# A change to a kernel

A Trainium2 kernel in raw Bass. Each change is traced through the code before it is run; then its result is given, and at the end why.

## The inputs

From the reference program:

~~~python
kernel_name = 'mk_flamingo_gated_d2_seqx_r4_cf8d42'
~~~

The reference program's inputs, by name, type and shape:

~~~text
x: float32 [16, 112, 256]
ctx_1024: float32 [16, 375, 256]
mask_BxS2_bk0: bool [16, 375]
g_xattn: float32 [2]
g_ffn: float32 [2]
L0_xattn_kv_gate: float32 []
L0_xattn_gamma_media: float32 [256]
L0_xattn_beta_media: float32 [256]
L0_xattn_gamma_lat: float32 [256]
L0_xattn_beta_lat: float32 [256]
L0_xattn_Wq: float32 [256, 512]
L0_xattn_Wk: float32 [256, 512]
L0_xattn_Wv: float32 [256, 512]
L0_xattn_Wout: float32 [512, 256]
L0_ffn_gate_w: float32 [8, 256]
L0_ffn_w1: float32 [8, 512, 256]
L0_ffn_w2: float32 [8, 256, 512]
L0_ffn_w3: float32 [8, 512, 256]
L1_xattn_g1: float32 [256]
L1_xattn_b1: float32 [256]
L1_xattn_g2: float32 [256]
L1_xattn_b2: float32 [256]
L1_xattn_Wq: float32 [256, 1024]
L1_xattn_Wkv: float32 [256, 2048]
L1_xattn_Wout: float32 [1024, 256]
L1_ffn_w1: float32 [1024, 256]
L1_ffn_conv_w: float32 [1024, 1, 3]
L1_ffn_conv_b: float32 [1024]
L1_ffn_w2: float32 [256, 1024]
~~~

## The kernel

This version passes the check below. Parts that the changes do not touch are left out, as marked.

~~~python
from contextlib import ExitStack
import concourse.bass as bass
from concourse import mybir
F32 = mybir.dt.float32
F16 = mybir.dt.float16
BF16 = mybir.dt.bfloat16
U8 = mybir.dt.uint8
I32 = mybir.dt.int32
ALU = mybir.AluOpType
ACT = mybir.ActivationFunctionType
AX = mybir.AxisListType
NSEQ, TOK, DIM = 16, 112, 256
CTX = 375
# ... lines 14 to 18 left out
EXPERTS, EB = 8, 4
FB = 8
CHUNK = 512
WSCALE = 64.0
# ... lines 23 to 29 left out
L0_CHUNKS, MOE_CHUNKS, L1_CHUNKS = 8, 6, 16
L0_Q, L0_K, L0_V, L0_O = 0, 2, 4, 6
L1_Q, L1_K, L1_V, L1_O = 8, 12, 16, 20
RES_CHUNKS = L0_CHUNKS + L1_CHUNKS
L1_AT = L0_CHUNKS + EXPERTS * MOE_CHUNKS
UP_WORDS, DOWN_WORDS = 4 * 2 * CHUNK, 2 * 2 * CHUNK
V_GAMMA, V_BETA, V_GLAT, V_BLAT = 0, 2, 4, 6
V_CONVW, V_CONVB = 16, 16 + 3 * FB
NVEC = V_CONVB + FB
V_GATED = NVEC
A_STEPS = 4 * NSEQ
PAIRS = A_STEPS + 8 * NSEQ
FIRST_STEP, LAST_STEP = -9, PAIRS + 21
PT_BUFS = 5
BATCHES = ((0, 6), (6, 16))
# ... lines 45 to 51 stand in the diff
    return 0 if j < A_STEPS else 1
def seq_of(j):
    return j // 4 if j < A_STEPS else (j - A_STEPS) // 8
# ... lines 55 to 67 left out
def tile(b, i):
    return i + (TILES[0] if b else 0)
def micro(j):
    found = [None, None, None]
    for b in range(2):
        i = j - first_tile_step(b)
        if 0 <= i < TILES[b]:
            found[0], found[2] = ("up", b, i, 0), ("up", b, i, 1)
        if 0 <= i - 1 < TILES[b]:
            found[1] = ("down", b, i - 1)
    return found
def slack(g):
    return 0 if g in (BATCHES[0][1] - 1, BATCHES[1][1] - 1) else 1
def combine_step(n):
    return start_b(n) - (6 if n in (BATCHES[0][0], BATCHES[1][0]) else 7)
# ... lines 83 to 95 stand in the diff
    return max(4 * n + at, first)
# ... lines 97 to 103 stand in the diff
    for g in range(PAIRS // 4):
        if j == 4 * g + 6 + slack(g):
            tasks.append(("o_turn", g))
        if j == 4 * g + 7 + slack(g):
            tasks.append(("o_proj", g))
# ... lines 109 to 115 stand in the diff
            tasks.append(("route", b))
    if j == WSUM_STEP:
        tasks.append(("wsum", 0))
    return tasks
# ... lines 120 to 125 stand in the diff
            tasks.append(("p_turn", n, 1))
        if j == 4 * n - 6:
            tasks.append(("p_lat", n))
        if j == start_b(n) - 5:
            tasks.append(("b_lat", n))
# ... lines 131 to 151 stand in the diff
def ordinals():
    x0, x1 = [], []
    for j in range(FIRST_STEP, LAST_STEP + 1):
        if is_pair(j + 2):
            x0.append(("q", j + 2))
        for t in early(j):
            (x0 if t[0] in X0_TASKS else x1).append(t)
        found = micro(j)
        x0 += [m[:3] for m in found[:2] if m and m[0] == "down"]
        for t in late(j):
            (x0 if t[0] in X0_TASKS else x1).append(t)
    return {t: i + 1 for i, t in enumerate(x0)}, {t: i + 1 for i, t in enumerate(x1)}
X0_AT, X1_AT = ordinals()
# ... lines 165 to 167 left out
def ring_uses():
    uses = []
    for j in range(FIRST_STEP, LAST_STEP + 1):
        m = micro(j)
        if is_pair(j + 2):
            uses.append(("k", j + 2))
        if m[0]:
            uses.append(m[0])
        if is_pair(j):
            uses.append(("v", j))
        if m[2]:
            uses.append(m[2])
# ... lines 180 to 182 left out
def build(nc, x_in, ctx_in, mask_in, weights_in, ffn_in, vectors_in, router_in, gates_in, out):
    with ExitStack() as stack:
# ... lines 185 to 188 left out
        def sem(name):
            return stack.enter_context(nc.semaphore(name))
# ... lines 191 to 211 left out
        before = sb("earlier_token", [128, 128], F16)
# ... lines 213 to 225 left out
        X = sb("x", [TOK, NSEQ, DIM])
# ... lines 227 to 235 left out
        mask8 = sb("mask_bytes", [TOK, CTX], U8)
# ... lines 237 to 252 left out
        xr = sb("moe_rows", [128, XR_SLOTS, 2 * DIM], F16)
# ... lines 254 to 261 left out
        ids = [sb(f"tile_experts_{b}", [1, TILES[b]], I32) for b in range(2)]
        nb_max = max(b - a for a, b in BATCHES)
        each8 = nb_max * EXPERTS
        rt = {name: spare[0][0:TOK, each8 * i:each8 * (i + 1)].rearrange("p (n e) -> p n e", e=EXPERTS)
              for i, name in enumerate(("one1", "one2", "keep1", "keep2", "exp1", "exp2", "t1", "t2"))}
        sel = spare[0][0:TOK, 8 * each8:8 * each8 + each8 // 2].bitcast(F16).rearrange("p (n e) -> p n e", e=EXPERTS)
        rv = sb("route_scalars", [TOK, 4, nb_max])
        cnt = sb("route_counts", [128, 4, EXPERTS])
        cmp_ = spare[0][:, 720:720 + max(TILES) * EXPERTS].rearrange("p (t e) -> p t e", e=EXPERTS)
        tex = spare[0][:, 960:960 + max(TILES)]
        late0, late1 = raw[:, 0], raw[:, 1]
        ctx_flat = ctxb[:].rearrange("p a t d -> p (a t d)")
        hacts = [flat[:, 0:FB * TOK].rearrange("p (b t) -> p b t", b=FB) for flat in (late0, ctx_flat)]
        hpads = [late0[:, 896 + 456 * j:896 + 456 * (j + 1)].rearrange("p (b t) -> p b t", b=4)
                 for j in range(2)]
        q2T = ctx_flat[:, 896:896 + 448].bitcast(F16).rearrange("p (k t) -> p k t", k=FB)
        rate = late0[:, 1808:1808 + TOK]
        rate2 = ctx_flat[:, 1344:1344 + TOK]
        fs = late0[0:TOK, 1920:1928]
        xnf = late1[0:TOK, 0:DIM]
        xqh = late1[0:TOK, 256:256 + DIM // 2].bitcast(F16)
        xqT = late1[:, 384:384 + TOK].bitcast(F16).rearrange("p (k t) -> p k t", k=KB)
        side = late1[:, 1024:1024 + 4 * TOK].rearrange("p (m t) -> p m t", m=4)
        yg = late1[0:TOK, 512:512 + 2 * DIM].rearrange("p (a d) -> p a d", a=2)
# ... lines 286 to 288 left out
        bX1h = bX1[:].bitcast(F16)
        pool_own = sem("pool_own")
# ... lines 291 to 302 stand in the diff
        stats_ready = {s: sem(f"stats_ready_{s}") for s in "PBMF"}
        rstd_ready = {s: sem(f"rstd_ready_{s}") for s in "PBMF"}
# ... lines 305 to 320 left out
        x1_filled, x1_drained = sem("x1_filled"), sem("x1_drained")
# ... lines 322 to 333 left out
        conv_begun, conv_done, ffn_tanh, ffn_act = (
            sem("conv_begun"), sem("conv_done"), sem("ffn_tanh"), sem("ffn_act"))
        conv_last, q2_last = sem("conv_last"), sem("q2_last")
        rate_ready, q2_ready, out_ready, stored = (
            sem("rate_ready"), sem("q2_ready"), sem("out_ready"), sem("stored"))
        def w(chunk, part, col, n):
            at = (2 * chunk + part) * CHUNK + col
            return W[:, at:at + n]
        def expert_half(c, part):
            e, i = c // MOE_CHUNKS, c % MOE_CHUNKS
            if i < 4:
                return eup[:, e % 2, (2 * i + part) * CHUNK:(2 * i + part + 1) * CHUNK]
            return edown[:, e % 2, (2 * i - 8 + part) * CHUNK:(2 * i - 7 + part) * CHUNK]
        def expert_raw(c):
            e, i = c // MOE_CHUNKS, c % MOE_CHUNKS
            return raw[:, e % 2, i * CHUNK:(i + 1) * CHUNK]
        def raw4(i):
            return raw[:, (i // 4) % 2, (i % 4) * CHUNK:(i % 4 + 1) * CHUNK]
        def bank(*use):
            return bR[RING_AT[use] % RING]
        def layer_chunks(j):
            if j < A_STEPS:
                return L0_Q, L0_K, L0_V, 1
            half = (j - A_STEPS) // 4 % 2
            return L1_Q + half, L1_K + half, L1_V + half, 2
# ... lines 359 to 367 left out
        def _(sp):
            sp.dma_start(ctxb[0:CP, 0], ctx_in[0].rearrange("(t p) d -> p t d", p=CP)).then_inc(ctx_loaded[0], 16)
            sp.dma_start(X[:, 0], x_in[0]).then_inc(x_loaded[0], 16)
# ... lines 371 to 387 stand in the diff
            def load_rows(b, i):
                t = tile(b, i)
                if i == 0:
                    sp.wait_ge(scattered[b], 16 * len(scatters(b)))
                if t >= 2:
                    sp.wait_ge(up_ready, 2 * (t - 2) + 2)
                sp.dma_start_transpose(xT[:, t % 2], xs[b][128 * i:128 * i + 128, :])\
                    .then_inc(xt_loaded[t % 2], 16)
            def load_expert(b, i, part):
                t = tile(b, i)
                if i == 0 and part == 0:
                    sp.wait_ge(slots_ready, b + 1)
                    sp.wait_ge(ex_stored[0], 32 * 4)
                    sp.wait_ge(ex_stored[1], 32 * 4)
                e = sp.value_load(ids[b][0:1, i:i + 1], min_val=0, max_val=EXPERTS - 1)
                if part == 0:
                    if t >= 2:
                        sp.wait_ge(up_ready, 2 * (t - 2) + 2)
                    sp.dma_start(eup[:, t % 2], up_dram[e]).then_inc(up_loaded[t % 2], 16)
                else:
                    if t >= 2:
                        sp.wait_ge(x0_filled, X0_AT[("down",) + ((b, i - 2) if i >= 2 else (0, TILES[0] - 2 + i))])
                    sp.dma_start(edown[:, t % 2], down_dram[e]).then_inc(down_loaded[t % 2], 16)
            def store_result(b, i):
                t = tile(b, i)
                sp.wait_ge(x0_drained, X0_AT[("down", b, i)])
                sp.dma_start(ys[b][128 * i:128 * i + 128, :], yo[:, t % 2]).then_inc(y_stored[t % 2], 16)
            def turn_probs(u):
                if u >= PT_BUFS:
                    sp.wait_ge(values_summed, u - PT_BUFS + 1)
                else:
                    sp.wait_ge(zeros_set, 1)
                sp.wait_ge(probs_split, u + 1)
                sp.dma_start_transpose(PT[u % PT_BUFS][:, 0:8 * TOK].rearrange("p (j q) -> p j q", j=8),
# ... lines 422 to 427 stand in the diff
                    if j == start_b(n) - 6:
                        load_mask(1, n)
                for b in range(2):
# ... lines 431 to 436 left out
                    if 0 <= i + 1 < TILES[b]:
                        load_rows(b, i + 1)
                    if 2 <= i + 1 < TILES[b]:
                        load_expert(b, i + 1, 0)
                    if 2 <= i < TILES[b]:
                        load_expert(b, i, 1)
                for n in range(NSEQ):
                    if j == f_step(n, "store"):
                        sp.wait_ge(out_ready, n + 1)
                        sp.dma_start(out[n], X[:, n]).then_inc(stored, 16)
# ... lines 447 to 449 left out
                for b in range(2):
                    i = j - first_tile_step(b)
                    if 0 <= i - 1 < TILES[b]:
                        store_result(b, i - 1)
            sp.wait_ge(stored, 16 * NSEQ)
        @block.gpsimd
        def _(pool):
# ... lines 457 to 488 left out
            def rstd(stage, n, cols):
# ... lines 490 to 495 left out
            def split_context(n, kb, layer):
                pool.wait_ge(x1_drained, X1_AT[("p_turn", n, kb)])
                if n == 0 and kb == 0:
                    pool.wait_ge(vectors_loaded, 48)
                c = 8 * layer + kb
                after(pool.tensor_scalar(aff[:, 0:CTX], rawT[:, kb], vec[:, c + V_GAMMA:c + V_GAMMA + 1],
                                         vec[:, c + V_BETA:c + V_BETA + 1], ALU.mult, ALU.add))
                pool.wait_ge(ctx_hi[layer], 2 * n + kb + 1)
                pool.tensor_tensor(kv[layer][:, n % 2, kb, 1, TOK:KEYS], aff[:, 0:CTX],
                                   kv[layer][:, n % 2, kb, 0, TOK:KEYS], ALU.subtract)\
                    .then_inc(ctx_lo[layer], 1)
                pool.wait_ge(ctx_lo[layer], 2 * n + kb + 1)
            def split_latents(layer, n):
                pool.wait_ge(x1_drained, X1_AT[("bp"[layer == 0] + "_lat", n)])
# ... lines 510 to 516 left out
                for i, (_, _, c) in enumerate(places):
                    for kb in range(KB):
                        scale, shift = latent_vec(c, kb)
# ... lines 520 to 531 left out
                pool.wait_ge(mask_loaded, 16 * (layer * NSEQ + n + 1))
                pool.tensor_scalar(mask[:, n % 2, TOK:KEYS], mask8[:], a, b, ALU.mult, ALU.add)\
                    .then_inc(kv_ready[layer], 1)
            def split_row(n):
                pool.wait_ge(row_hi, n + 1)
                slot = n % XR_SLOTS
                pool.tensor_tensor(xr[0:TOK, slot, DIM:2 * DIM], xnm[:], xr[0:TOK, slot, 0:DIM],
# ... lines 539 to 543 left out
            def split_hidden(b, i, half):
                t = tile(b, i)
                h = 2 * t + half
                f = act[:, h % 2].rearrange("p (m t) -> p m t", m=2)
                if t >= 2:
                    pool.wait_ge(x0_filled, X0_AT[("down",) + ((b, i - 2) if i >= 2 else (0, TILES[0] - 2 + i))])
                pool.wait_ge(gated, h + 1)
                after(pool.tensor_copy(aT[:, t % 2, 0, 2 * half:2 * half + 2], f))
                pool.tensor_tensor(aT[:, t % 2, 1, 2 * half:2 * half + 2], f,
                                   aT[:, t % 2, 0, 2 * half:2 * half + 2], ALU.subtract).then_inc(act_split, 1)
# ... lines 554 to 560 stand in the diff
                    xr[0:TOK, n % XR_SLOTS], None).then_inc(scattered[b], 16)
            def gather(n):
                b = batch_of(n)
                if n == 0:
                    pool.wait_ge(l1_split, L1_CHUNKS)
                if n == BATCHES[b][0]:
                    last = tile(b, TILES[b] - 1)
# ... lines 568 to 573 left out
                        yg[:, k], None, ys[b],
                        bass.IndirectOffsetOnAxis(ap=idx[:, k, n:n + 1], axis=0)).then_inc(gathered, 16)
# ... lines 576 to 582 stand in the diff
                    after(pool.tensor_tensor(side, hpads[j][:, :, tap:tap + TOK], w_tap, ALU.mult))
                    last = pool.tensor_tensor(hacts[n % 2][:, 4 * j:4 * j + 4, :], hacts[n % 2][:, 4 * j:4 * j + 4, :],
# ... lines 585 to 587 left out
                last.then_inc(conv_done, 1)
            def f_scale(n, j):
                h = hacts[n % 2][:, 4 * j:4 * j + 4, :]
                pool.wait_ge(x1_drained, X1_AT[("f_rate", n)])
                after(pool.tensor_tensor(h, h, rate2.rearrange("p (o t) -> p o t", o=1).to_broadcast([128, 4, TOK]),
# ... lines 593 to 599 stand in the diff
                for n in range(NSEQ):
                    if j == p_step(n, -8, -10):
                        rstd("P", n, CT + 1)
                    if j == 4 * n + 8 + slack(n):
                        rstd("M", n, 1)
                    if j == start_b(n) - 5:
                        rstd("B", n, 1)
                    if j == f_step(n, "rstd"):
                        rstd("F", n, 1)
                for t in early(j - 1):
                    if t[0] == "m_turn":
                        split_row(t[1])
                m = micro(j - 1)[2]
                if m:
# ... lines 614 to 619 stand in the diff
                    split_latents(0, 0)
                    split_context(0, 0, 1)
                    split_context(0, 1, 1)
                if (j + 3) % 4 == 0 and 0 < (j + 3) // 4 < NSEQ:
                    split_latents(0, (j + 3) // 4)
                for t in late(j - 2):
                    if t[0] == "p_turn" and t[1]:
                        split_context(t[1], t[2], 1)
                    if t[0] == "b_lat":
# ... lines 629 to 648 stand in the diff
                    first = SCATTERS[b] * (j - routed(b) - 3)
                    for n, k in scatters(b)[max(first, 0):max(first + SCATTERS[b], 0)]:
# ... lines 651 to 654 left out
        @block.scalar
        def _(act_e):
# ... lines 657 to 662 stand in the diff
            act_e.activation(tgate[:], gates[:, 0:4], ACT.Tanh).then_inc(gates_ready, 1)
            def load_context(n):
                if n >= 2:
                    act_e.wait_ge(x1_filled, X1_AT[("p_turn", n - 2, 1)])
                act_e.dma_start(ctxb[0:CP, n % 2], ctx_in[n].rearrange("(t p) d -> p t d", p=CP))\
                    .then_inc(ctx_loaded[n % 2], 16)
# ... lines 669 to 677 left out
            def load_weights(j):
                if j == -3:
# ... lines 680 to 687 stand in the diff
                    if e + 2 < EXPERTS:
# ... lines 689 to 702 stand in the diff
                act_e.activation(w(c, 0, 0, CHUNK), raw4(c), ACT.Copy, scale=WSCALE).then_inc(l0_hi, 1)
            def round_expert(c):
                e = c // MOE_CHUNKS
                if c % MOE_CHUNKS == 0:
                    act_e.wait_ge(raw_loaded[e % 2], 16 * (1 + e // 2 + 1))
                    if e >= 2:
# ... lines 709 to 716 stand in the diff
                act_e.wait_ge(scores_masked, u + 1)
                if u % 8 == 0 and g >= 2:
                    act_e.wait_ge(out_normed, g - 1)
                act_e.activation(S[:, u % 4, 0:KEYS], S[:, u % 4, 0:KEYS], ACT.Exp,
                                 bias=rmin[:, u % 4:u % 4 + 1], scale=-1.0,
# ... lines 722 to 726 left out
            def round_q(j):
# ... lines 728 to 730 left out
                act_e.activation(qT[:, j % 2, 0, :], bX0[:, 0:TOK], ACT.Copy, scale=-0.125 / WSCALE)\
                    .then_inc(q_hi, 1)
            def round_k(j):
# ... lines 734 to 736 left out
                act_e.activation(kT[:, j % 2, 0, :], bank("k", j)[:, 0:KW], ACT.Copy, scale=1 / WSCALE)\
                    .then_inc(k_hi, 1)
            def round_v(j):
# ... lines 740 to 742 left out
                act_e.activation(vN[:, j % 2, 0], bank("v", j)[:].rearrange("p (t d) -> p t d", t=4), ACT.Copy,
                                 scale=1 / WSCALE).then_inc(v_hi, 1)
            def round_hidden(b, i, half):
# ... lines 746 to 751 left out
            def copy_result(b, i):
                t = tile(b, i)
                act_e.wait_ge(x0_filled, X0_AT[("down", b, i)])
                if t >= 2:
                    act_e.wait_ge(y_stored[t % 2], 16 * (t // 2))
                act_e.activation(yo[:, t % 2], bX0[:, 0:DIM], ACT.Copy).then_inc(x0_drained, 1)
            def part(task):
                name, n = task[0], task[1]
                if name == "p_turn":
                    kb = task[2]
                    act_e.wait_ge(x1_drained, X1_AT[task])
                    if n >= 2:
                        act_e.wait_ge(spilled[n % 2], 16 * (n // 2))
                    act_e.activation(kv[1][:, n % 2, kb, 0, TOK:KEYS], rawT[:, kb], ACT.Identity,
                                     scale=vec[:, 8 + kb + V_GAMMA:9 + kb + V_GAMMA],
                                     bias=vec[:, 8 + kb + V_BETA:9 + kb + V_BETA]).then_inc(ctx_hi[1], 1)
                elif name == "b_lat":
                    act_e.wait_ge(x1_drained, X1_AT[task])
                    if n >= 2:
                        act_e.wait_ge(v_ready, start_b(n - 1))
                    for kb in range(KB):
                        scale, shift = latent_vec(8 + V_GLAT, kb)
                        last = act_e.activation(kv[1][:, n % 2, kb, 0, 0:TOK], latT[:, kb], ACT.Identity,
                                                scale=scale, bias=shift)
                    last.then_inc(lat_hi[1], 1)
                elif name == "o_turn":
                    act_e.wait_ge(x1_filled, X1_AT[task])
                    act_e.activation(oT[:, 0], bX1[:, 0:4 * TOK].rearrange("p (m t) -> p m t", m=4),
                                     ACT.Copy).then_inc(o_hi, 1)
# ... lines 781 to 788 stand in the diff
                elif name == "f_up":
                    conv(n, task[2])
            def round_context(n):
                if n >= 2:
                    act_e.wait_ge(v_ready, 4 * (n - 1))
                for kb in range(KB):
                    act_e.wait_ge(x1_drained, X1_AT[("p_turn", n, kb)])
                    act_e.activation(kv[0][:, n % 2, kb, 0, TOK:KEYS], rawT[:, kb], ACT.Identity,
                                     scale=vec[:, kb + V_GAMMA:kb + V_GAMMA + 1],
                                     bias=vec[:, kb + V_BETA:kb + V_BETA + 1]).then_inc(ctx_hi[0], 1)
            def round_latents(n):
                act_e.wait_ge(x1_drained, X1_AT[("p_lat", n)])
                if n == 0:
                    act_e.wait_ge(gates_scaled, 1)
                for dst, c in ((latq[:, n % 2], V_GLAT), (kv[0][:, n % 2, :, :, 0:TOK], V_GATED)):
                    for kb in range(KB):
                        scale, shift = latent_vec(c, kb)
                        last = act_e.activation(dst[:, kb, 0], latT[:, kb], ACT.Identity, scale=scale, bias=shift)
                last.then_inc(lat_hi[0], 1)
            def conv(n, j):
                act_e.wait_ge(x1_drained, X1_AT[("f_up", n, j)])
                for i in range(4):
                    b = 4 * j + i
                    last = act_e.activation(hacts[n % 2][:, b, :], hpads[j][:, i, 0:TOK], ACT.Identity,
                                            scale=vec[:, V_CONVW + b:V_CONVW + b + 1],
# ... lines 814 to 823 stand in the diff
            for j in STEPS:
                for n in range(2, NSEQ):
# ... lines 826 to 843 left out
                if is_pair(j + 2):
                    round_k(j + 2)
# ... lines 846 to 856 stand in the diff
                if halves_in_step(j):
                    round_v(j)
# ... lines 859 to 864 left out
                for n in range(NSEQ):
                    for i in range(2):
                        if j == f_step(n, f"tanh{i}"):
# ... lines 868 to 882 left out
        def _(pe):
            pe.wait_ge(consts_set, 1)
            pe.wait_ge(zeros_set, 1)
# ... lines 886 to 946 left out
            def sum_values(j):
                pe.wait_ge(v_split, j + 1)
                for h in range(2):
# ... lines 950 to 955 left out
                    for t in range(4):
                        for a, b in PASSES:
                            at = TOK * (4 * a + t)
# ... lines 959 to 962 left out
            def up(b, i, half):
# ... lines 964 to 970 left out
                for q in range(4):
                    mat, m = q // 2, 2 * half + q % 2
                    k = 0
                    for kb in range(KB):
                        for a, c in PASSES:
                            at = (2 * (2 * mat + kb) + a) * CHUNK + 128 * m
# ... lines 977 to 980 left out
            def down(b, i):
                t = tile(b, i)
                pe.wait_ge(x0_drained, X0_AT[("down", b, i)] - 1)
# ... lines 984 to 986 left out
                for m in range(EB):
                    for a, c in PASSES:
                        at = (2 * (m // 2) + c) * CHUNK + DIM * (m % 2)
# ... lines 990 to 998 left out
            def part(task):
# ... lines 1000 to 1002 left out
                else:
                    pe.wait_ge(x1_drained, X1_AT[task] - 1)
                if name == "p_turn":
# ... lines 1006 to 1010 left out
                    last.then_inc(x1_filled, 1)
                elif name in ("p_lat", "b_lat", "m_turn"):
# ... lines 1013 to 1022 left out
                    last.then_inc(x1_filled, 1)
                elif name == "o_turn":
# ... lines 1025 to 1028 left out
                    last.then_inc(x1_filled, 1)
                elif name == "o_proj":
# ... lines 1031 to 1037 left out
                    last.then_inc(x1_filled, 1)
                elif name == "m_gate":
                    pe.wait_ge(x1_drained, X1_AT[("m_turn", n)])
# ... lines 1041 to 1057 left out
                elif name == "wsum":
                    pe.wait_ge(wsum_ready, 1)
                    pe.matmul(bX0[:, 0:2], ones[:].to_broadcast([128, 128]), wtot[:], start=True,
                              stop=True).then_inc(x0_filled, 1)
                elif name == "f_turn":
                    pe.wait_ge(xq_ready, n + 1)
                    pe.matmul(bX1[:, 256:256 + TOK], fs[:, 2:3].to_broadcast([TOK, 128]), idf[0:TOK, 0:TOK],
# ... lines 1065 to 1068 left out
                    last.then_inc(x1_filled, 1)
                elif name == "f_up":
# ... lines 1071 to 1076 left out
                    last.then_inc(x1_filled, 1)
                elif name == "f_max":
# ... lines 1079 to 1082 left out
                    last.then_inc(x1_filled, 1)
                elif name == "f_rate":
                    pe.wait_ge(rate_ready, n + 1)
                    pe.matmul(bX1[:, 0:TOK], fs[:, 6:7].to_broadcast([TOK, 128]), idf[0:TOK, 0:TOK],
# ... lines 1087 to 1094 stand in the diff
                    last.then_inc(x1_filled, 1)
            for j in STEPS:
                if j == 0:
                    pe.wait_ge(l0_split, L0_CHUNKS)
                if j == A_STEPS - 2:
                    pe.wait_ge(l1_split, L1_CHUNKS)
                    pe.wait_ge(ffn_rounded, 8)
# ... lines 1102 to 1115 left out
                for t in early(j):
                    part(t)
# ... lines 1118 to 1126 left out
        def _(dve):
# ... lines 1128 to 1134 left out
            dve.memset(mask[:, :, 0:TOK], 0.0).then_inc(zeros_set, 1)
# ... lines 1136 to 1142 left out
            def split_chunk(c):
                dve.wait_ge(l0_hi, c + 1)
                dve.scalar_tensor_tensor(w(c, 1, 0, CHUNK), raw4(c), WSCALE, w(c, 0, 0, CHUNK), ALU.mult,
# ... lines 1146 to 1150 left out
            def split_l1_chunk(c):
                dve.wait_ge(l1_hi, c + 1)
                dve.scalar_tensor_tensor(w(L0_CHUNKS + c, 1, 0, CHUNK), raw4(c), WSCALE,
                                         w(L0_CHUNKS + c, 0, 0, CHUNK), ALU.mult, ALU.subtract)\
                    .then_inc(l1_split, 1)
            def quantise_ffn_weights(j):
                for c in range(2 * (j - FFN_SUM_STEP), 2 * (j - FFN_SUM_STEP) + 2):
                    if 0 <= c < 8:
                        if c % 4 == 0:
                            dve.wait_ge(raw_loaded[c // 4], 16 * 6)
                        last = dve.tensor_reduce(wabs[:, c:c + 1], raw4(c), AX.X, ALU.add,
                                                 apply_absolute_value=True)
                        if c == 7:
# ... lines 1164 to 1171 stand in the diff
                    dve.tensor_scalar(chunk, chunk, ROUND, -1.0, ALU.subtract, ALU.max)
                    dve.drain()
                    dve.tensor_scalar(wffn[:, at:at + CHUNK], chunk, 1.0, None, ALU.min).then_inc(ffn_rounded, 1)
            def mask_scores(u):
# ... lines 1176 to 1179 left out
                dve.tensor_tensor_reduce(out=S[:, u % 4, 0:KEYS], in0=bS[u % 2][0:TOK, 0:KEYS],
                                         in1=mask[:, m, 0:KEYS], scale=1.0, scalar=3.0e38,
# ... lines 1182 to 1196 left out
            def norm_out(g):
                dve.wait_ge(values_summed, 8 * g + 8)
                if g:
                    dve.wait_ge(x1_filled, X1_AT[("o_turn", g - 1)])
                dve.reciprocal(rinv[:], rsum[:, g % 2])
                dve.drain()
                dve.tensor_tensor(wide[:].rearrange("p (h d) -> p h d", h=8),
                                  bO[0:TOK, :].rearrange("p (h d) -> p h d", h=8),
                                  rinv[:].rearrange("p (h o) -> p h o", o=1).to_broadcast([TOK, 8, HD]),
                                  ALU.mult).then_inc(out_normed, 1)
            def stats(stage, n):
                at = 4 + "MBF".index(stage)
                dve.bn_stats(bn[0:TOK, at, :], X[:, n])
                dve.drain()
                dve.bn_aggr(mv[stage][0:TOK, 0, :], bn[0:TOK, at, :]).then_inc(stats_ready[stage], 1)
            def p_norm_context(n):
                dve.wait_ge(ctx_loaded[n % 2], 16 * (n // 2 + 1))
# ... lines 1214 to 1221 stand in the diff
                    dve.bn_aggr(mv["P"][0:CP, t, :], bn[0:CP, t, :])
                dve.bn_aggr(mv["P"][0:TOK, CT, :], bn[0:TOK, CT, :]).then_inc(stats_ready["P"], 1)
            def p_apply(n):
# ... lines 1225 to 1230 left out
                if n:
                    dve.wait_ge(x1_filled, X1_AT[("p_lat", n - 1)])
                dve.tensor_scalar(xn[:], X[:, n], mv["P"][0:TOK, CT, 0:1], r[0:TOK, CT:CT + 1],
                                  ALU.subtract, ALU.mult).then_inc(lat_normed, 1)
            def apply_x(stage, n, dst):
                dve.wait_ge(rstd_ready[stage], n + 1)
                return dve.tensor_scalar(dst, X[:, n], mv[stage][0:TOK, 0, 0:1], rs[stage][0:TOK, 0:1],
                                         ALU.subtract, ALU.mult)
            def m_apply(n):
                if n:
                    dve.wait_ge(x1_filled, X1_AT[("m_turn", n - 1)])
                    dve.wait_ge(row_ready, n)
                apply_x("M", n, xnm[:]).then_inc(m_normed, 1)
            def b_apply(n):
                dve.wait_ge(x1_filled, X1_AT[("b_lat", n - 1) if n else ("p_lat", NSEQ - 1)])
                apply_x("B", n, xn[:]).then_inc(b_normed, 1)
            def combine(n):
                dve.wait_ge(gathered, 32 * (n + 1))
                for k in range(2):
                    last = dve.scalar_tensor_tensor(X[:, n], yg[:, k], R[:, k, n:n + 1], X[:, n],
# ... lines 1251 to 1286 left out
            def place_rows(b):
# ... lines 1288 to 1326 left out
                dve.tensor_scalar(ids[b][:], tex[0:1, 0:nt], EXPERTS - 1.0, None, ALU.min).then_inc(slots_ready, 1)
# ... lines 1328 to 1354 left out
            def f_scale_rows(n):
                if n:
                    dve.wait_ge(x1_filled, X1_AT[("f_turn", n - 1)])
                apply_x("F", n, xnf)
                dve.drain()
                dve.tensor_reduce(fs[:, 0:1], xnf, AX.X, ALU.max, apply_absolute_value=True)
# ... lines 1361 to 1372 left out
            def conv_sides(n, j):
                dve.wait_ge(conv_begun, 2 * n + j + 1)
                for tap in (1, 2):
                    if tap == 2:
                        dve.drain()
                    for i in range(4):
                        b = 4 * j + i
                        c = V_CONVW + FB * tap + b
                        last = dve.scalar_tensor_tensor(hacts[n % 2][:, b, :], hpads[j][:, i, tap:tap + TOK],
                                                        vec[:, c:c + 1], hacts[n % 2][:, b, :], ALU.mult, ALU.add)
                last.then_inc(conv_last, 1)
            def f_scale(n, j):
                h = hacts[n % 2][:, 4 * j:4 * j + 4, :]
                dve.tensor_tensor(h, h, rate2.rearrange("p (o t) -> p o t", o=1).to_broadcast([128, 4, TOK]), ALU.mult)
                dve.drain()
                dve.tensor_scalar(h, h, ROUND, None, ALU.add)
                dve.drain()
                dve.tensor_scalar(q2T[:, 4 * j:4 * j + 4], h, ROUND, None, ALU.subtract).then_inc(q2_last, 1)
            def f_act(n, j):
                dve.wait_ge(ffn_tanh, 2 * n + j + 1)
                dve.scalar_tensor_tensor(hacts[n % 2][:, 4 * j:4 * j + 4, :], hpads[j][:, :, 1:TOK + 1], 1.0,
                                         hacts[n % 2][:, 4 * j:4 * j + 4, :], ALU.add, ALU.mult).then_inc(ffn_act, 1)
                dve.drain()
            def part(task):
# ... lines 1397 to 1399 left out
                else:
                    dve.wait_ge(x1_filled, X1_AT[task])
                if name == "p_turn":
# ... lines 1403 to 1406 left out
                    dve.tensor_copy(rawT[:, kb], bX1[:, 0:CTX]).then_inc(x1_drained, 1)
# ... lines 1408 to 1417 left out
                elif name == "o_proj":
                    i = seq_of_group(n)
                    g = 0 if n < NSEQ else 1
                    dve.scalar_tensor_tensor(X[:, i], bX1[0:TOK, 0:DIM], tgs[0:TOK, g:g + 1], X[:, i],
# ... lines 1422 to 1426 left out
                elif name == "m_gate":
                    dve.tensor_copy(LG[:, n], bX0[0:TOK, 0:EXPERTS]).then_inc(x0_drained, 1)
# ... lines 1429 to 1437 left out
                elif name == "f_turn":
                    dve.tensor_copy(xqT, bX1h[:, 0:KB * TOK].rearrange("p (k t) -> p k t", k=KB))
                    dve.tensor_copy(rate, bX1[:, 256:256 + TOK]).then_inc(x1_drained, 1)
# ... lines 1441 to 1469 left out
            for j in STEPS:
# ... lines 1471 to 1498 left out
                for n in range(NSEQ):
                    if j == combine_step(n):
                        combine(n)
                    if j == start_b(n) - 6:
                        stats("B", n)
                    if j == start_b(n) - 5:
                        b_apply(n)
                    if j == f_step(n, "stats"):
                        stats("F", n)
                    if j == f_step(n, "rows"):
# ... lines 1509 to 1520 stand in the diff
                quantise_ffn_weights(j)
                for c in l1_chunk(j - 1):
# ... lines 1523 to 1525 left out
                for t in early(j):
                    part(t)
                for n in range(NSEQ):
                    if j == 4 * n + 7 + slack(n):
                        stats("M", n)
                    if j == 4 * n + 8 + slack(n):
# ... lines 1532 to 1541 left out
                for g in range(PAIRS // 4):
                    if not slack(g) and j == 4 * g + 5:
# ... lines 1544 to 1548 left out
def kernel(x, ctx_1024, mask_BxS2_bk0, g_xattn, g_ffn, L0_xattn_kv_gate, L0_xattn_gamma_media,
# ... lines 1550 to 1557 left out
    def rows(m):
# ... lines 1559 to 1593 left out
~~~

## The check

Each version is built for the chip and then run in the instruction-level simulator with its race detector on. The run must end, and the outputs must be finite and agree with the reference within bounds. A version can fail by a data race, a semaphore race, a deadlock, NaN or inf, wrong values, a read of memory that it has not written, or a refusal by the build. The simulator fills memory that was never written with NaN and refuses most reads of bytes that still belong to an earlier tile.

## Change 1, to the kernel above

~~~diff
--- before.py
+++ after.py
@@ -45,7 +45,8 @@
 TILES = tuple((2 * TOK * (b - a) + EXPERTS * 127) // 128 for a, b in BATCHES)
 SCATTERS = (3, 4)
 XR_SLOTS = 10
-ZERO_DMAS = sum(-(-t // XR_SLOTS) for t in TILES)
+ZERO_SLOTS = XR_SLOTS // 2
+ZERO_PIECES = [(b, t, min(ZERO_SLOTS, TILES[b] - t)) for b in range(2) for t in range(0, TILES[b], ZERO_SLOTS)]
 def is_pair(j):
     return 0 <= j < PAIRS
 def layer_of(j):
@@ -83,13 +84,15 @@
 F_STEPS = {"stats": 13, "rstd": 14, "rows": 15, "round": 16, "turn": 16, "up0": 17, "up1": 18, "sides0": 19,
            "sides1": 20, "tanh0": 19, "tanh1": 20, "act0": 20, "act1": 21, "max0": 20, "max1": 21, "rate": 22,
            "scale0": 23, "scale1": 24, "down": 26, "store": 27}
-LAST_HALF = (NSEQ - 1, 1)
-F_QUICK = {"stats": 13, "rstd": 13, "rows": 13, "round": 13, "turn": 13, "up0": 14, "up1": 15, "sides0": 16,
-           "sides1": 17, "tanh0": 16, "tanh1": 17, "act0": 17, "act1": 18, "max0": 17, "max1": 18, "rate": 19,
-           "scale0": 20, "scale1": 21, "down": 22, "store": 23}
-F_MIDDLE = {**F_STEPS, "stats": 13, "rstd": 14, "rows": 14, "round": 15, "turn": 15, "up0": 16, "up1": 17,
-            "sides0": 18, "sides1": 19, "tanh0": 18, "tanh1": 19, "act0": 19, "act1": 20, "max0": 19, "max1": 20,
-            "rate": 22, "scale0": 23, "scale1": 24}
+F_MIDDLE = {"stats": 13, "rstd": 14, "rows": 14, "round": 14, "turn": 15, "up0": 16, "up1": 17, "sides0": 18,
+            "sides1": 19, "tanh0": 18, "tanh1": 19, "act0": 19, "act1": 20, "max0": 19, "max1": 20, "rate": 21,
+            "scale0": 22, "scale1": 23, "down": 26, "store": 27}
+F_QUICK = {"stats": 13, "rstd": 13, "rows": 13, "round": 13, "turn": 13, "up0": 14, "up1": 14, "sides0": 15,
+           "sides1": 15, "tanh0": 15, "tanh1": 16, "act0": 16, "act1": 16, "max0": 16, "max1": 17, "rate": 17,
+           "scale0": 18, "scale1": 18, "down": 20, "store": 21}
+EARLY_UP, EARLY_MAX, EARLY_RATE = ((NSEQ - 2, 0),), ((NSEQ - 2, 1),), (NSEQ - 3,)
+def on_vector(n, half):
+    return n >= NSEQ - 2 and half == 1
 def f_step(n, name):
     return start_b(n) + (F_QUICK if n >= NSEQ - 2 else F_MIDDLE if n == NSEQ - 3 else F_STEPS)[name]
 def p_step(n, first, at):
@@ -97,7 +100,7 @@
 def early(j):
     tasks = []
     for n in range(NSEQ):
-        if j == 4 * n + 10 + slack(n):
+        if not slack(n) and j == 4 * n + 10:
             tasks.append(("m_gate", n))
         if j == 4 * n + 9 + slack(n):
             tasks.append(("m_turn", n))
@@ -109,7 +112,12 @@
     for n in range(NSEQ):
         if j == f_step(n, "down"):
             tasks.append(("f_down", n))
-        if n == NSEQ - 3 and j == f_step(n, "rate"):
+        for i in range(2):
+            if (n, i) in EARLY_UP and j == f_step(n, f"up{i}"):
+                tasks.append(("f_up", n, i))
+            if (n, i) in EARLY_MAX and j == f_step(n, f"max{i}"):
+                tasks.append(("f_max", n, i))
+        if n in EARLY_RATE and j == f_step(n, "rate"):
             tasks.append(("f_rate", n))
     for b in range(2):
         if j == routed(b) + 2:
@@ -120,6 +128,8 @@
 def late(j):
     tasks = []
     for n in range(NSEQ):
+        if slack(n) and j == 4 * n + 11:
+            tasks.append(("m_gate", n))
         if j == 4 * n - 8:
             tasks.append(("p_turn", n, 0))
         if j == 4 * n - 7:
@@ -131,21 +141,21 @@
         if j == f_step(n, "turn"):
             tasks.append(("f_turn", n))
         for i in range(2):
-            if j == f_step(n, f"up{i}"):
+            if (n, i) not in EARLY_UP and j == f_step(n, f"up{i}"):
                 tasks.append(("f_up", n, i))
         for i in range(2):
-            if j == f_step(n, f"max{i}"):
+            if (n, i) not in EARLY_MAX and j == f_step(n, f"max{i}"):
                 tasks.append(("f_max", n, i))
-        if n != NSEQ - 3 and j == f_step(n, "rate"):
+        if n not in EARLY_RATE and j == f_step(n, "rate"):
             tasks.append(("f_rate", n))
     return tasks
 EXPERT_STEP = 1
-WSUM_STEP = 31
-FFN_SUM_STEP, FFN_STEP = 26, 32
-L1_STEP = 41
+WSUM_STEP = 40
+FFN_SUM_STEP, FFN_STEP = 35, 41
+L1_STEP = 46
 def expert_chunks(j):
-    i = 2 * (j - EXPERT_STEP)
-    return range(i, i + 2) if 0 <= i < EXPERTS * MOE_CHUNKS else range(0)
+    i = j - EXPERT_STEP
+    return range(3 * i // 2, 3 * (i + 1) // 2) if 0 <= 3 * i // 2 < EXPERTS * MOE_CHUNKS else range(0)
 def l1_chunk(j):
     return range(j - L1_STEP, j - L1_STEP + 1) if 0 <= j - L1_STEP < L1_CHUNKS else range(0)
 X0_TASKS = ("m_gate", "route", "wsum")
@@ -291,12 +301,13 @@
         consts_set, zeros_set = sem("consts_set"), sem("zeros_set")
         vectors_loaded = sem("vectors_loaded")
         gates_ready, gates_scaled = sem("gates_ready"), sem("gates_scaled")
-        x_loaded, mask_loaded = [sem(f"x_loaded_{i}") for i in range(3)], sem("mask_loaded")
+        x_loaded, mask_loaded = [sem(f"x_loaded_{i}") for i in range(4)], sem("mask_loaded")
         ctx_loaded = [sem("ctx_loaded_0"), sem("ctx_loaded_1")]
         raw_loaded = [sem("raw_loaded_0"), sem("raw_loaded_1")]
         l0_hi, l0_split = sem("l0_hi"), sem("l0_split")
         ex_hi, ex_split = sem("ex_hi"), sem("ex_split")
         l1_hi, l1_split = sem("l1_hi"), sem("l1_split")
+        l1_loaded = [sem(f"l1_loaded_{i}") for i in range(8)]
         ex_stored = [sem("ex_stored_0"), sem("ex_stored_1")]
         wsum_ready, wsum_spread, ffn_rounded = sem("wsum_ready"), sem("wsum_spread"), sem("ffn_rounded")
         rows_zeroed = sem("rows_zeroed")
@@ -371,17 +382,15 @@
             sp.dma_start(vec[:, 0:NVEC], vectors_in).then_inc(vectors_loaded, 16)
             sp.dma_start(gates[:], gates_in.to_broadcast([128, 5])).then_inc(vectors_loaded, 16)
             sp.dma_start(router[:], router_in).then_inc(vectors_loaded, 16)
-            sp.dma_start(mask8[:], mask_in[0].to_broadcast([TOK, CTX])).then_inc(mask_loaded, 16)
             sp.dma_start(ctxb[0:CP, 1], ctx_in[1].rearrange("(t p) d -> p t d", p=CP)).then_inc(ctx_loaded[1], 16)
             sp.dma_start(X[:, 1], x_in[1]).then_inc(x_loaded[1], 16)
-            sp.dma_start(X[:, 2:NSEQ], x_in[2:NSEQ].rearrange("n t d -> t n d")).then_inc(x_loaded[2], 16)
-            sp.wait_ge(zeros_set, 1)
-            for b in range(2):
+            sp.dma_start(mask8[:], mask_in[0].to_broadcast([TOK, CTX])).then_inc(mask_loaded, 16)
+            sp.dma_start(X[:, 2:6], x_in[2:6].rearrange("n t d -> t n d")).then_inc(x_loaded[2], 16)
+            def zero_rows(b, t, n):
                 rows = xs[b].rearrange("(p t) c -> p (t c)", p=128)
-                for at in range(0, TILES[b] * 2 * DIM, XR_SLOTS * 2 * DIM):
-                    n = min(XR_SLOTS * 2 * DIM, TILES[b] * 2 * DIM - at)
-                    sp.dma_start(rows[:, at:at + n], xr[:].rearrange("p s c -> p (s c)")[:, 0:n])\
-                        .then_inc(rows_zeroed, 16)
+                at, size = 2 * DIM * t, 2 * DIM * n
+                sp.dma_start(rows[:, at:at + size], xr[:, ZERO_SLOTS:].rearrange("p s c -> p (s c)")[:, 0:size])\
+                    .then_inc(rows_zeroed, 16)
             def load_mask(layer, n):
                 sp.wait_ge(kv_ready[layer if n else 0], n if n or not layer else NSEQ)
                 sp.dma_start(mask8[:], mask_in[n].to_broadcast([TOK, CTX])).then_inc(mask_loaded, 16)
@@ -422,6 +431,10 @@
                                        PR[:, u % 4].rearrange("p a c -> p (a c)"))\
                     .then_inc(turned[u % PT_BUFS], 16)
             for j in STEPS:
+                if j == -2:
+                    sp.dma_start(X[:, 6:NSEQ], x_in[6:NSEQ].rearrange("n t d -> t n d")).then_inc(x_loaded[3], 16)
+                if 0 <= j - 1 < len(ZERO_PIECES):
+                    zero_rows(*ZERO_PIECES[j - 1])
                 if (j - 3) % 4 == 0 and 0 < (j + 5) // 4 < NSEQ:
                     load_mask(0, (j + 5) // 4)
                 for n in range(NSEQ):
@@ -554,7 +567,7 @@
             def scatter(b, n, k):
                 if (n, k) == scatters(b)[0]:
                     pool.wait_ge(slots_ready, b + 1)
-                    pool.wait_ge(rows_zeroed, 16 * ZERO_DMAS)
+                    pool.wait_ge(rows_zeroed, 16 * len(ZERO_PIECES))
                 pool.wait_ge(row_ready, n + 1)
                 pool.indirect_dma_start(
                     xs[b], bass.IndirectOffsetOnAxis(ap=idx[:, k, n:n + 1], axis=0),
@@ -576,7 +589,7 @@
             def conv_sides(n, j):
                 pool.wait_ge(conv_begun, 2 * n + j + 1)
                 if n or j:
-                    pool.wait_ge(conv_done, 2 * n + j)
+                    pool.wait_ge(conv_done, 2 * n + j - (1 if n == NSEQ - 1 else 0))
                 for tap in (1, 2):
                     c = V_CONVW + FB * tap + 4 * j
                     w_tap = vec[:, c:c + 4].rearrange("p (m o) -> p m o", o=1).to_broadcast([128, 4, TOK])
@@ -593,7 +606,7 @@
                                          ALU.mult))
                 after(pool.tensor_scalar(h, h, ROUND, None, ALU.add))
             def f_round(n):
-                m = slice(0, FB if n < NSEQ - 1 else FB // 2)
+                m = slice(0, FB // 2 if on_vector(n, 1) else FB)
                 pool.tensor_scalar(q2T[:, m], hacts[n % 2][:, m], ROUND, None, ALU.subtract).then_inc(q2_ready, 1)
             pool.wait_ge(zeros_set, 1)
             for j in STEPS:
@@ -614,6 +627,7 @@
                     split_hidden(m[1], m[2], m[3])
                 if (j + 4) % 4 == 0 and 0 < (j + 4) // 4 < NSEQ:
                     split_context((j + 4) // 4, 0, 0)
+                    split_context((j + 4) // 4, 1, 0)
                 if j == -5:
                     split_context(0, 0, 0)
                     split_context(0, 1, 0)
@@ -629,20 +643,18 @@
                         split_latents(1, t[1])
                 for n in range(NSEQ):
                     for i in range(2):
-                        if (n, i) != LAST_HALF and j == f_step(n, f"sides{i}"):
+                        if not on_vector(n, i) and j == f_step(n, f"sides{i}"):
                             conv_sides(n, i)
                     for i in range(2):
-                        if (n, i) != LAST_HALF and j == f_step(n, f"scale{i}"):
+                        if not on_vector(n, i) and j == f_step(n, f"scale{i}"):
                             f_scale(n, i)
-                            if i == 1 or n == NSEQ - 1:
+                            if i == 1 or on_vector(n, 1):
                                 f_round(n)
                 if is_pair(j):
                     split_probs(2 * j)
                 m = micro(j)[0]
                 if m:
                     split_hidden(m[1], m[2], m[3])
-                if (j + 4) % 4 == 0 and 0 < (j + 4) // 4 < NSEQ:
-                    split_context((j + 4) // 4, 1, 0)
                 if is_pair(j):
                     split_probs(2 * j + 1)
                 for b in range(2):
@@ -657,6 +669,7 @@
             def load_raw(r, at, n, src, col):
                 act_e.dma_start(raw[:, at, 0:n * CHUNK], src[:, col * CHUNK:(col + n) * CHUNK])\
                     .then_inc(raw_loaded[at], 16)
+            act_e.wait_ge(ctx_loaded[0], 16)
             load_raw(0, 0, 4, weights_in, 0)
             load_raw(1, 1, 4, weights_in, 4)
             act_e.wait_ge(vectors_loaded, 48)
@@ -680,8 +693,8 @@
                     act_e.wait_ge(l0_split, L0_CHUNKS)
                     load_raw(2, 0, 6, weights_in, L0_CHUNKS)
                     load_raw(3, 1, 6, weights_in, L0_CHUNKS + MOE_CHUNKS)
-                e = (j - 1 - EXPERT_STEP) // 3 - 1
-                if (j - 1 - EXPERT_STEP) % 3 == 0 and 0 <= e < EXPERTS:
+                e = (j - 1 - EXPERT_STEP) // 4 - 1
+                if (j - 1 - EXPERT_STEP) % 4 == 0 and 0 <= e < EXPERTS:
                     act_e.wait_ge(ex_split, MOE_CHUNKS * (e + 1))
                     act_e.dma_start(up_dram[e], eup[:, e % 2]).then_inc(ex_stored[e % 2], 16)
                     act_e.dma_start(down_dram[e], edown[:, e % 2]).then_inc(ex_stored[e % 2], 16)
@@ -689,14 +702,14 @@
                         load_raw(e + 4, e % 2, 6, weights_in, L0_CHUNKS + MOE_CHUNKS * (e + 2))
                     else:
                         load_raw(e + 4, e % 2, 4, ffn_in, 4 * (e - 6))
-                if j in (FFN_STEP + 5, FFN_STEP + 9):
-                    i = (j - FFN_STEP - 5) // 4
-                    act_e.wait_ge(ffn_rounded, 4 * i + 4)
-                    load_raw(12 + i, i, 4, weights_in, L1_AT + 4 * i)
-                if j in (L1_STEP + 5, L1_STEP + 9):
-                    i = (j - L1_STEP - 5) // 4
-                    act_e.wait_ge(l1_split, 4 * i + 4)
-                    load_raw(14 + i, i, 4, weights_in, L1_AT + 8 + 4 * i)
+                c = j - L1_STEP + 4
+                if 0 <= c < L1_CHUNKS:
+                    if c < 8:
+                        act_e.wait_ge(ffn_rounded, c + 1)
+                    else:
+                        act_e.wait_ge(l1_split, c - 7)
+                    at = L1_AT + c
+                    act_e.dma_start(raw4(c), weights_in[:, at * CHUNK:(at + 1) * CHUNK]).then_inc(l1_loaded[c % 8], 16)
             def round_chunk(c):
                 if c % 4 == 0:
                     act_e.wait_ge(raw_loaded[c // 4], 16)
@@ -709,8 +722,7 @@
                         act_e.wait_ge(ex_stored[e % 2], 32 * (e // 2))
                 act_e.activation(expert_half(c, 0), expert_raw(c), ACT.Copy, scale=WSCALE).then_inc(ex_hi, 1)
             def round_l1_chunk(c):
-                if c % 4 == 0:
-                    act_e.wait_ge(raw_loaded[c // 4 % 2], 16 * (7 + c // 8))
+                act_e.wait_ge(l1_loaded[c % 8], 16 * (c // 8 + 1))
                 act_e.activation(w(L0_CHUNKS + c, 0, 0, CHUNK), raw4(c), ACT.Copy, scale=WSCALE).then_inc(l1_hi, 1)
             def exp(u):
                 g = u // 8
@@ -781,8 +793,8 @@
                 elif name == "m_turn":
                     slot = n % XR_SLOTS
                     act_e.wait_ge(m_normed, n + 1)
-                    if n == 0:
-                        act_e.wait_ge(rows_zeroed, 16 * ZERO_DMAS)
+                    if n == ZERO_SLOTS:
+                        act_e.wait_ge(rows_zeroed, 16 * len(ZERO_PIECES))
                     if n >= XR_SLOTS:
                         act_e.wait_ge(scattered[0], 16 * len(scatters(0)))
                     act_e.activation(xr[0:TOK, slot, 0:DIM], xnm[:], ACT.Copy).then_inc(row_hi, 1)
@@ -814,10 +826,10 @@
                                             bias=vec[:, V_CONVB + b:V_CONVB + b + 1])
                 last.then_inc(conv_begun, 1)
             def conv_tanh(n, j):
-                if (n, j) == LAST_HALF:
-                    act_e.wait_ge(conv_last, 1)
+                if on_vector(n, j):
+                    act_e.wait_ge(conv_last, n - NSEQ + 3)
                 else:
-                    act_e.wait_ge(conv_done, 2 * n + j + 1)
+                    act_e.wait_ge(conv_done, 2 * n + j + (0 if n == NSEQ - 1 else 1))
                 act_e.activation(hpads[j][:, :, 1:TOK + 1], hacts[n % 2][:, 4 * j:4 * j + 4, :], ACT.Tanh, scale=0.5)\
                     .then_inc(ffn_tanh, 1)
             act_e.wait_ge(zeros_set, 1)
@@ -846,11 +858,15 @@
                 if m[0]:
                     round_hidden(m[0][1], m[0][2], m[0][3])
                 for t in early(j):
-                    part(t)
+                    if t[0] != "f_up":
+                        part(t)
                 if is_pair(j):
                     act_e.drain()
                     round_probs(2 * j)
                     round_probs(2 * j + 1)
+                for t in early(j):
+                    if t[0] == "f_up":
+                        part(t)
                 load_weights(j)
                 for t in late(j - 1):
                     part(t)
@@ -1087,8 +1103,8 @@
                               start=True, stop=True).then_inc(x1_filled, 1)
                 elif name == "f_down":
                     pe.wait_ge(q2_ready, n + 1)
-                    if n == NSEQ - 1:
-                        pe.wait_ge(q2_last, 1)
+                    if on_vector(n, 1):
+                        pe.wait_ge(q2_last, n - NSEQ + 3)
                     for b in range(FB):
                         last = pe.matmul(bX1[0:TOK, 0:DIM], q2T[:, b, :], w_down[:, b, :],
                                          start=b == 0, stop=b == FB - 1)
@@ -1164,8 +1180,9 @@
                             dve.drain()
                             dve.tensor_reduce(wtot[:], wabs[:].rearrange("p (m c) -> p m c", m=2), AX.X, ALU.add)\
                                 .then_inc(wsum_ready, 1)
-                i = j - FFN_STEP
-                if 0 <= i < 8:
+                for i in range(2 * (j - FFN_STEP), 2 * (j - FFN_STEP) + 2):
+                    if not 0 <= i < 8:
+                        continue
                     chunk, at = raw4(i), i * CHUNK
                     dve.tensor_scalar(chunk, chunk, winv[:, i // 4:i // 4 + 1], ROUND, ALU.mult, ALU.add)
                     dve.drain()
@@ -1214,8 +1231,8 @@
                 for t in range(CT):
                     dve.bn_stats(bn[0:CP, t, :], ctxb[0:CP, n % 2, t, :])
             def p_norm_rest(n):
-                if n < 3:
-                    dve.wait_ge(x_loaded[n], 16)
+                if n in (0, 1, 2, 6):
+                    dve.wait_ge(x_loaded[min(n, 3)], 16)
                 dve.bn_stats(bn[0:TOK, CT, :], X[:, n])
                 dve.drain()
                 for t in range(CT):
@@ -1509,12 +1526,12 @@
                         f_scale_rows(n)
                     if j == f_step(n, "round"):
                         f_round_rows(n)
-                    if (n, 1) == LAST_HALF and j == f_step(n, "sides1"):
+                    if on_vector(n, 1) and j == f_step(n, "sides1"):
                         conv_sides(n, 1)
                     for i in range(2):
                         if j == f_step(n, f"act{i}"):
                             f_act(n, i)
-                    if (n, 1) == LAST_HALF and j == f_step(n, "scale0"):
+                    if on_vector(n, 1) and j == f_step(n, "scale1"):
                         f_scale(n, 1)
                 for c in expert_chunks(j - 1):
                     split_expert(c)
~~~

### Trace

1. Hunks in order.
   - Zero pieces replace `ZERO_DMAS`.
   - The F tables, `EARLY_*` and `on_vector` are rewritten.
   - `m_gate`, `f_up`, `f_max` and `f_rate` move between `early` and `late`, which moves their bX0/bX1 ordinals.
   - Expert, FFN and L1 steps shift.
   - Semaphores `x_loaded` (4) and `l1_loaded` (8) are added.
   - SP loads of X and mask are reordered; zeroing of `xs` runs from `xr[:, 5:]` inside the loop.
   - Pool: the scatter count, the `conv_done` arithmetic, the `q2T` slice and the context split order change.
   - ACT: an extra `ctx_loaded` wait, a new store cadence, per-chunk L1 loads, the `m_turn` wait and `conv_tanh` counts change.
   - PE: the `q2_last` count changes. DVE: two FFN chunks run per step, the X waits change, and `conv_sides`/`f_scale` cover n = 14 and 15.

2. Zeroing. `TILES` is 2360//128 = 18 and 3256//128 = 25, so the pieces number 4 + 5 = 9, issued at j = 1..9. Is the source zeroed without SP's removed `zeros_set` wait? At j = -1 SP runs `load_mask(0, 1)`, which waits `kv_ready[0]` >= 1. Pool increments that after its own `pool.wait_ge(zeros_set, 1)`, so the order reaches SP. Rows n = 0..4 use slots 0..4, outside the source; n = 5 waits for 16*9. Scatters wait for the same total. Only the full total of the shared semaphore is used; by the Trainium skill's page on DMA, a partial count does not tell which bytes have landed.

3. X loads. `X[:, 2:6]` signals index 2 and `X[:, 6:]` signals index 3. `p_norm_rest` waits at n = 2 and n = 6 with `min(n, 3)` = 2 and 3. Later rows follow on the same queue, so all 16 rows are covered.

4. Experts. `expert_chunks` gives j = 1: chunk 0; j = 2: chunks 1, 2; j = 32: chunks 46, 47. Expert 0 is split by step 5 and stored at j = 6; expert 7 is split by 33 and stored at 34. The FFN raw loads are issued at 30 and 34, sums run at 35..38, wsum at 40, rounding at 41..44. This chain moves forward.

5. L1 loads. Chunk c is loaded at step 42 + c. c = 0 waits `ffn_rounded` >= 1 (step 41); c = 8 waits `l1_split` >= 1, made at step 47, before step 50. `l1_loaded[c % 8]` reaches 16, then 32, one load in flight each. Chunk 15 is split in DVE's step 62, while PE waits for all 16 at the top of step 62 (`A_STEPS - 2`). Could DVE need PE's step 62 first? The lines at the start of DVE's step are left out, so this stays undecided.

6. Convolution counts. Pool now skips (14,1) and (15,1). `conv_done` is 28 after n = 13, 29 after (14,0), 30 after (15,0). `conv_tanh(15,0)` waits 30 + 0 = 30; `conv_sides(15,0)` waits 30 - 1 = 29; `conv_sides(14,0)` waits 28. `conv_last` and `q2_last` wait n - 13 = 1 and 2. All match.

7. `m_gate` in `late`. `ordinals` already sorts late tasks by `X0_TASKS`, after the step's `down`. n = 4 falls at 27 late, before n = 5's `m_turn` at 29. The source of the gate is replaced only after PE fills the next `m_turn`, which is behind the gate on PE's queue.

8. FFN timing for the tail. `seq_of` assigns eight steps per sequence after `A_STEPS` = 64, so `start_b(13)` = 168, `start_b(14)` = 176, `start_b(15)` = 184 (its definition is left out; only the spacing of 8 matters).
   - n = 13: rate 189, scale0 190, scale1 191, down 168 + 26 = 194.
   - n = 14: max1 193, rate 176 + 17 = 193, scale0 and scale1 176 + 18 = 194.
   - Before the change n = 14 had rate 195 and scale0 196, after the down of n = 13 at 194.

9. `q2T` is one buffer: `q2T = ctx_flat[:, 896:896 + 448]`, with no index n. Does anything hold n = 14's writes until PE has read n = 13's values in `f_down(13)`? `f_down` reads `q2T[:, b, :]` for all eight b, at early 194.
   - DVE's writer is `f_scale(14, 1)` at step 194, placed before `for t in early(j)`. It writes `q2T[:, 4:8]`, and its printed body has no semaphore wait, only drains. DVE has not yet waited for `x1_filled` of `f_down(13)`, since that is in the later early tasks.
   - Pool's writer is `f_round(14)` at step 194, on `q2T[:, 0:4]`. It has no wait; `f_scale(14, 0)` waits only `x1_drained` at the ordinal of `("f_rate", 14)`.

10. Does that ordinal cover the down? `f_rate(14)` is late at 193 (`EARLY_RATE` holds only 13) and `f_down(13)` is early at 194, so the rate has the smaller X1 ordinal. Its drain says nothing about `f_down(13)`. Worse, PE's `x1_drained, X1_AT[task] - 1` wait keeps `f_down(13)` back until `f_rate(14)` is drained, the same event that frees Pool. In the old order the rate at 195 came after the down, and that ordinal gave the protection.

11. Is there another path? `q2_ready` >= 14 orders Pool's n = 13 write before PE's read, not the read before n = 14's write. `conv_last` and `ffn_act` for n = 14 concern earlier steps. The engines are independent processors joined only by semaphores, as the Trainium skill's architecture overview states. No edge runs from PE's `f_down(13)` to either write.

12. The pair 14/15 for comparison: down(14) = 196, rate(15) = 201, scale(15) = 202, so the ordinal covers it. Pair 12/13: down(12) = 186, scale0(13) = 190, covered by rate(13). Only 13/14 is broken. The `fs` columns may suffer too, with `f_max(14, 1)` at 193 ahead of `f_down(13)`; those lines are left out.

13. Weighing: the unordered read and writes of `q2T` exist on every schedule and should be reported by the race detector before outputs are compared. Wrong values would be the consequence; step 5's possible stall rests on unseen lines. The forecast is a data race on `q2T` between PE's `f_down(13)` and the writes of n = 14 by Pool and DVE.

Verdict before the run: it fails with a data race (chance of passing: 10 in 100).

### Result

The version deadlocked.

~~~text
DeadlockException: Deadlock detected!
simulate(): machine quiescent with 10 timeline(s) still parked — deadlock:
  Core 0: DVE waits for PL, PL waits for DVE.
  Core 0: DVE is stuck at I-32066 (TensorScalarPtr, kernel.py:1267): gathered (Sem202) is 0 and must be >= 32. PL I-4066 (DMACopy, kernel.py:586) would add 16, but comes 2 instructions after I-4063, where PL is stuck; 31 more instructions would add to it.
  Core 0: PL is stuck at I-4063 (EventSemaphore, just before kernel.py:586): l1_split (Sem120) is 11 and must be >= 16. DVE I-32076 (TensorScalarPtr, kernel.py:1169) would add 1, but comes 9 instructions after I-32066, where DVE is stuck; 4 more instructions would add to it.
  Core 0: PE is stuck at I-16933 (EventSemaphore, just before kernel.py:1043): x1_drained (Sem180) is 86 and must be >= 87. DVE I-32078 (TensorCopy, kernel.py:1442) would add 1, but comes 10 instructions after I-32066, where DVE is stuck; 201 more instructions would add to it.
  Core 0: ACT is stuck at I-7642 (Activation, kernel.py:732): scores_masked (Sem166) is 118 and must be >= 119. DVE I-35835 (ISA, kernel.py:1197) would add 1, but comes 15 instructions after I-32066, where DVE is stuck; 265 more instructions would add to it.
  Core 0: SP is stuck at I-1063 (DmaTransposeAnt, kernel.py:430): probs_split (Sem168) is 116 and must
~~~

## Trying a fix

DVE sits in combine(0), at step 58, and needs `gathered` >= 32. PL, before gather(0), needs `l1_split` >= 16 and sees 11. With `L1_STEP` = 46 and one chunk a step, chunk c is split at 47 + c: 11 splits by step 57, the twelfth behind the combine. The old 41 put split 16 at step 57, so the move to 46 set it off. The wait must stay: `yg` lies in `raw`, under chunk 13. A repair that keeps this count and the order of the combine and the splits must finish sixteen splits by 57; starting earlier would meet `ffn_rounded`. Three chunks per two steps round chunk 15 at 56, provided the loads keep pace. Steps 9 and 10 found another fault: `f_down(13)` at 194 trails `f_rate(14)`. It also lost the order that protects `rate2`, so its step moves to 193. SP's line is cut.

~~~diff
--- before.py
+++ after.py
@@ -87,5 +87,5 @@
 F_MIDDLE = {"stats": 13, "rstd": 14, "rows": 14, "round": 14, "turn": 15, "up0": 16, "up1": 17, "sides0": 18,
             "sides1": 19, "tanh0": 18, "tanh1": 19, "act0": 19, "act1": 20, "max0": 19, "max1": 20, "rate": 21,
-            "scale0": 22, "scale1": 23, "down": 26, "store": 27}
+            "scale0": 22, "scale1": 23, "down": 25, "store": 27}
 F_QUICK = {"stats": 13, "rstd": 13, "rows": 13, "round": 13, "turn": 13, "up0": 14, "up1": 14, "sides0": 15,
            "sides1": 15, "tanh0": 15, "tanh1": 16, "act0": 16, "act1": 16, "max0": 16, "max1": 17, "rate": 17,
@@ -158,5 +158,6 @@
     return range(3 * i // 2, 3 * (i + 1) // 2) if 0 <= 3 * i // 2 < EXPERTS * MOE_CHUNKS else range(0)
 def l1_chunk(j):
-    return range(j - L1_STEP, j - L1_STEP + 1) if 0 <= j - L1_STEP < L1_CHUNKS else range(0)
+    i = j - L1_STEP
+    return range(3 * i // 2, 3 * (i + 1) // 2) if 0 <= 3 * i // 2 < L1_CHUNKS else range(0)
 X0_TASKS = ("m_gate", "route", "wsum")
 def ordinals():
@@ -703,6 +704,5 @@
                     else:
                         load_raw(e + 4, e % 2, 4, ffn_in, 4 * (e - 6))
-                c = j - L1_STEP + 4
-                if 0 <= c < L1_CHUNKS:
+                for c in l1_chunk(j + 3):
                     if c < 8:
                         act_e.wait_ge(ffn_rounded, c + 1)
~~~

Split 16 returns to DVE's step 57, ahead of combine(0). Loads run three steps before rounding, so each reused `raw` piece was split at least one step earlier and FFN rounding stays ahead. `f_down(13)`, early at 193, now precedes `f_max(14, 1)` and `f_rate(14)`, whose ordinal protects `q2T` again. The risks are ACT's left-out rounding loop, likely over `l1_chunk(j)`, and tail waits that the deadlock hid; a pass is likelier than not. Chance of passing: 76 in 100.

The patched version passed the check.

The run confirms that the patched version ends and passes; it was not run on a chip. The patch cures the deadlock. It gives up one chunk per step and one step of load lead, and runs `f_down(13)` a step earlier. The hunk that moves it, the first of the three, was not tested alone, so no run shows the `q2T` fault. The try was wrong that `rate2` lost its protection. In Pool's step 191 `conv_sides(14, 0)` comes after `f_scale(13, 1)`, and its `conv_done` count of 29 reaches DVE through `conv_tanh(14, 0)` and `f_act(14, 0)` at step 192, before DVE drains `f_rate(14)` at 194. The forecast guessed at ACT's left-out rounding loop. "The wait must stay" holds, but `yg` itself needs only 14 splits.

## Why change 1 failed

A producer must be able to make every increment that a wait counts before it blocks on something that stands behind that wait. Here both halves are in the engines' program order: `combine(n)` stands before `for c in l1_chunk(j - 1)` in DVE's step, and `gather` takes its wait before it issues any DMA. Before the change, the smaller `L1_STEP` put the last split one step ahead of the first combine.

A chip would hang too. Both waits are in the engines' own streams, and the Trainium skill's page on hangs lists an unsatisfiable set of semaphore waits as a cause. No chip run was made.

The trace in hindsight. Step 5 went wrong. It computed correctly that "Chunk 15 is split in DVE's step 62", but tested that only against PE's wait at step 62 and then left the matter undecided over unprinted lines. Pool's wait in `gather`, DVE's wait in `combine`, `combine_step`, and the order of the combine before the split loop were all printed. With `start_b(0)` = 64, which step 8 had derived in effect, step 58 against step 62 shows the cycle.

Step 13's ranking falls with it: the run stops at step 58, long before the step-194 accesses. The `q2T` overlap of steps 9 to 11 follows from the printed lines, but no run reached it unpatched; the patched version moves `f_down(13)` ahead of `f_rate(14)`. The counts in steps 2, 4, 6 and 8 hold on recount. Step 1 misstates one move: `f_rate` does not change between `early` and `late`, since `EARLY_RATE` holds only `NSEQ - 3`, which was already the early one; only its steps change.

To carry over. When a change delays a producer's schedule, list every wait on its semaphore, whatever the count. For each, compare the step in which the producer makes the last increment counted with the earliest step at which the same engine blocks on something behind that wait, including the order inside that step.
